# DLRM-style embedding lookup, pairwise dot-product interaction, and three-layer MLP

A Trainium2 kernel in raw Bass, and a series of changes to it. Each change is traced through the code, then its result is given.

The batch of 2048 samples runs as 16 tiles of 128 in 4 laps, and two tiles make one of 8 chunks. The Pool queue gathers nineteen tables into `rows`, PE transposes them, and the other seven tables are looked up by one-hot matmuls whose one-hots the vector engine builds; ACT copies all of it into `emb`. PE forms Gram matrices of four samples at a time, ACT copies them to `gram`, and SP sends them through a DRAM scratch into `pairs`, and loads `x_mlp`, for each chunk. PE then runs seven MLP accumulations per chunk, alternating between `mlp_ps[0]` and `mlp_ps[1]`, and ACT drains each one with `take_acc`. `steps` and the cut tables give PE and ACT the same interleaving, and semaphore counts computed from the chunk, tile and item numbers order the engines.

## The inputs

The reference program's inputs, by name, type and shape:

~~~text
r_dense_features: float32 [2048, 128]
ids: int32 [2048, 26]
tbl_0: float32 [1250, 128]
tbl_1: float32 [1250, 128]
tbl_2: float32 [12500, 128]
tbl_3: float32 [12500, 128]
tbl_4: float32 [12500, 128]
tbl_5: float32 [12500, 128]
tbl_6: float32 [1250, 128]
tbl_7: float32 [1250, 128]
tbl_8: float32 [1000, 128]
tbl_9: float32 [1000, 128]
tbl_10: float32 [1000, 128]
tbl_11: float32 [125000, 128]
tbl_12: float32 [1250, 128]
tbl_13: float32 [1000, 128]
tbl_14: float32 [1250, 128]
tbl_15: float32 [1250, 128]
tbl_16: float32 [12500, 128]
tbl_17: float32 [12500, 128]
tbl_18: float32 [1250, 128]
tbl_19: float32 [1000, 128]
tbl_20: float32 [12500, 128]
tbl_21: float32 [1000, 128]
tbl_22: float32 [12500, 128]
tbl_23: float32 [1250, 128]
tbl_24: float32 [1250, 128]
tbl_25: float32 [1250, 128]
W_top1: float32 [607, 512]
b_top1: float32 [512]
W_top2: float32 [512, 256]
b_top2: float32 [256]
W_top3: float32 [256, 1]
~~~

## The kernel

This version passes the check below.

~~~python
import numpy as np
import concourse.bass as bass
from concourse import mybir
from contextlib import ExitStack
F32 = mybir.dt.float32
F32R = mybir.dt.float32r
I32 = mybir.dt.int32
ACT = mybir.ActivationFunctionType
ALU = mybir.AluOpType
BATCH, DIM, TABLES = 2048, 128, 26
FEATURES = TABLES + 1
HID1, HID2 = 512, 256
PAIRS = FEATURES * (FEATURES - 1) // 2
P = 128
TILE, CHUNK_TILES, LAP_TILES = P, 2, 4
TILES = BATCH // TILE
CHUNK = TILE * CHUNK_TILES
CHUNKS = BATCH // CHUNK
LAPS = TILES // LAP_TILES
MEMBERS, GROUPS = 4, TILE // 4
CHUNK_GROUPS = GROUPS * CHUNK_TILES
GROUP_COLS = MEMBERS * FEATURES
BATCH_GROUPS = 4
GRAM_BATCHES = GROUPS // BATCH_GROUPS
PART_ROWS = 125
TURNS = [([8, 9], 8), ([10, 13], 8), ([19, 21], 8), ([0], 10)]
PICKED = [f for of_turn, _ in TURNS for f in of_turn]
PARTS_OF = {f: parts for of_turn, parts in TURNS for f in of_turn}
GATHERED = [f for f in range(TABLES) if f not in PICKED]
PLACE = {f: 1 + n for n, f in enumerate(GATHERED + PICKED)}
UNIT = 4
UNITS = [GATHERED[n:n + UNIT] for n in range(0, len(GATHERED), UNIT)]
NU = len(UNITS)
NT = len(TURNS)
MOST = max(len(of_turn) for of_turn, _ in TURNS)
PICK_ITEMS = [(turn, part) for turn, (_, parts) in enumerate(TURNS) for part in range(parts)]
PICKS = len(PICK_ITEMS)
PICK_END = [sum(parts for _, parts in TURNS[:turn + 1]) for turn in range(NT)]
PART_KINDS = sorted(set(PARTS_OF.values()))
RING = 3
PART_AT = {f: sum(PARTS_OF[g] for g in PICKED[:n]) for n, f in enumerate(PICKED)}
ALL_PARTS = sum(PARTS_OF[f] for f in PICKED)
SHIFTS = (FEATURES - 1) // 2
PAIR_TILES = 3
PAIR_F = FEATURES // PAIR_TILES
PAIR_ROWS = SHIFTS * PAIR_F
WRAP_F = FEATURES - SHIFTS
H1_TILES, H2_TILES = HID1 // P, HID2 // P
ACCS = H1_TILES + H2_TILES + 1
LAST_K = [PAIR_TILES] * H1_TILES + [H1_TILES - 1] * H2_TILES + [H2_TILES - 1]
MLP_ITEMS = [(acc, k) for acc in range(ACCS) for k in range(LAST_K[acc] + 1)]
FIRST_CUTS = dict(pick=[0, 7, 14, 21, 28, PICKS])
SECOND_CUTS = dict(gram=[0, 4, 8, 8, 8, GRAM_BATCHES], pick=[0, 4, 11, 18, 26, PICKS])
ODD_CUTS = dict(gram=[0, 1, 2, 4, 6, GRAM_BATCHES], pick=[0, 7, 14, 21, 28, PICKS])
EVEN_CUTS = dict(gram=[0, 3, 6, 8, 8, GRAM_BATCHES], mlp=[0, 4, 8, 12, 19, len(MLP_ITEMS)])
LAST_CUTS = dict(gram=[0, 2, 4, 6, 8, GRAM_BATCHES], mlp=[0, 0, 4, 11, 18, len(MLP_ITEMS)])
def merge(*lists):
    keyed = [((n + 0.5) / len(x), i, v) for i, x in enumerate(lists) for n, v in enumerate(x)]
    return [v for _, _, v in sorted(keyed, key=lambda k: k[:2])]
def events(t, j, u):
    cuts = (FIRST_CUTS if t == 0 else SECOND_CUTS if t == 1 else LAST_CUTS if t == TILES - 1
            else ODD_CUTS if j % 2 else EVEN_CUTS)
    items = dict(gram=range(GRAM_BATCHES), pick=range(PICKS), mlp=MLP_ITEMS)
    return [("unit", u)] + merge(*([(kind, n) for n in items[kind][at[u]:at[u + 1]]] for kind, at in cuts.items()))
def steps(emit, lap, tiles):
    for j in tiles:
        t = LAP_TILES * lap + j if isinstance(lap, int) else None
        for u in range(NU):
            for kind, which in events(t, j, u):
                if kind != "mlp" or t != 2:
                    emit(kind, which, lap, j)
def gram_tile(lap, j):
    return (lap, j - 1) if j else (lap - 1, LAP_TILES - 1)
def mlp_chunk(lap, j):
    return 2 * lap + (j + 1) // 2 - 2
def pick_chunk(lap, j):
    return 2 * lap + (j + 1) // 2, (j + 1) // 2 % 2
def build(nc, ids, picked_ids, x_t, tables, w_pairs, w_dense_a, w_dense_b, b1, w2, b2, w3, eye, row_of, out):
    ids_t = ids.rearrange("(t p) f -> t p f", p=P)
    picked_ids_c = picked_ids.rearrange("n (c m) -> c n m", m=CHUNK)
    x_tiles = x_t.rearrange("d (t p) -> t d p", p=TILE)
    x_chunks = x_t.rearrange("d (c n) -> c d n", n=CHUNK)
    out_v = out.rearrange("(c j s q) o -> c o s j q", j=CHUNK_TILES, s=MEMBERS, q=GROUPS)
    scratch = nc.dram_tensor("gram_scratch", [2, FEATURES + SHIFTS, FEATURES, MEMBERS, CHUNK_GROUPS], F32).ap()
    with ExitStack() as ctx:
        def sb(name, shape, dt=F32):
            return ctx.enter_context(nc.sbuf_tensor(name, shape, dt))
        def pb(name):
            return ctx.enter_context(nc.psum_tensor(name, [P, 512], F32))
        def sem(name):
            return ctx.enter_context(nc.semaphore(name))
        index = sb("index", [P, LAP_TILES, TABLES], I32)
        rows = sb("rows", [P, 2, len(GATHERED), DIM])
        x_tile = sb("x_tile", [P, 2, TILE])
        emb = sb("emb", [P, LAP_TILES, GROUPS, MEMBERS, FEATURES])
        halves = sb("halves", [PART_ROWS, 2, ALL_PARTS * DIM], F32R)
        row_sb = sb("row_sb", [PART_ROWS, len(PART_KINDS), max(PART_KINDS)])
        picked_ids_sb = sb("picked_ids_sb", [PART_ROWS, len(PICKED), CHUNK], I32)
        one_hot = sb("one_hot", [PART_ROWS, RING, MOST * CHUNK], F32R)
        gram = sb("gram", [GROUP_COLS, GROUP_COLS, CHUNK_GROUPS])
        pairs = sb("pairs", [PAIR_ROWS, PAIR_TILES, MEMBERS, CHUNK_GROUPS])
        x_mlp = sb("x_mlp", [P, CHUNK])
        pair_halves = sb("pair_halves", [PAIR_ROWS, 2, PAIR_TILES, CHUNK], F32R)
        wp_halves = sb("wp_halves", [PAIR_ROWS, 2, PAIR_TILES, HID1], F32R)
        wx_sb = sb("wx_sb", [P, HID1])
        w2_sb = sb("w2_sb", [P, H1_TILES, HID2])
        w3_sb = sb("w3_sb", [P, H2_TILES])
        b1_sb = sb("b1_sb", [P, H1_TILES])
        b2_sb = sb("b2_sb", [P, H2_TILES])
        eye_sb = sb("eye_sb", [P, P])
        h1 = sb("h1", [P, H1_TILES, CHUNK])
        h2 = sb("h2", [P, H2_TILES, CHUNK])
        y_row = h2[0:1, 0, :]
        spare = emb[:, 1:4].rearrange("p j q s f -> p (j q s f)")
        raw_tables = [spare[0:PART_ROWS, PART_AT[f] * DIM:(PART_AT[f] + PARTS_OF[f]) * DIM] for f in PICKED]
        wxb_sb = spare[:, ALL_PARTS * DIM:ALL_PARTS * DIM + HID1]
        wp_at = ALL_PARTS * DIM + HID1
        wp_sb = spare[0:PAIR_ROWS, wp_at:wp_at + PAIR_TILES * HID1].rearrange("r (k n) -> r k n", k=PAIR_TILES)
        unit_ps = [pb(f"unit_ps{i}") for i in range(2)]
        gram_ps = [pb(f"gram_ps{i}") for i in range(2)]
        mlp_ps = [pb(f"mlp_ps{i}") for i in range(2)]
        turn_ps = [pb(f"turn_ps{i}") for i in range(2)]
        index_in = [sem(f"index_in{i}") for i in range(LAP_TILES)]
        x_in = [sem(f"x_in{i}") for i in range(2)]
        picked_in = [sem(f"picked_in{i}") for i in range(NT)]
        gathered = [[sem(f"gathered{i}_{u}") for u in range(NU)] for i in range(2)]
        table_in = [sem(f"table_in{n}") for n in range(len(PICKED))]
        high_split, low_split = sem("high_split"), sem("low_split")
        weights_in, row_in, eye_in = sem("weights_in"), sem("row_in"), sem("eye_in")
        dense_summed = sem("dense_summed")
        x_placed = sem("x_placed")
        unit_ready, unit_taken = sem("unit_ready"), sem("unit_taken")
        one_hot_ready, one_hot_used, turn_taken = sem("one_hot_ready"), sem("one_hot_used"), sem("turn_taken")
        gram_ready, gram_taken = sem("gram_ready"), sem("gram_taken")
        scratch_out = sem("scratch_out")
        x_mlp_in, pairs_in = sem("x_mlp_in"), [sem(f"pairs_in{k}") for k in range(PAIR_TILES)]
        wp_split, pairs_high_split, pairs_split = sem("wp_split"), sem("pairs_high_split"), sem("pairs_split")
        mlp_ready = sem("mlp_ready")
        h1_taken, h2_taken, y_taken, y_out = sem("h1_taken"), sem("h2_taken"), sem("y_taken"), sem("y_out")
        gram_left = sem("gram_left")
        units_opened, loads_opened = sem("units_opened"), sem("loads_opened")
        WEIGHT_DMAS, SCRATCH_DMAS = 7, 2 * MEMBERS
        def emb_place(j, place, n):
            return emb[:, j, :, :, place:place + n].rearrange("d q s f -> d f s q")
        def number(lap, j):
            return LAP_TILES * lap + j
        def table_half(half, n):
            at = PART_AT[PICKED[n]] * DIM
            return halves[:, half, at:at + PARTS_OF[PICKED[n]] * DIM]
        def early(lap, j, tiles):
            return isinstance(lap, int) and number(lap, j) < tiles
        block = ctx.enter_context(nc.Block())
        @block.sync
        def _(sp):
            def load_index(lap, j):
                t = number(lap, j)
                if not early(lap, j, LAP_TILES):
                    sp.wait_ge(unit_ready, NU * (t - LAP_TILES + 1))
                    sp.sem_inc(loads_opened, 1)
                sp.dma_start(index[:, j, :], ids_t[t]).then_inc(index_in[j], 16)
            def load_x(lap, j):
                t = number(lap, j)
                if not early(lap, j, 2):
                    sp.wait_ge(x_placed, t - 1)
                    sp.sem_inc(loads_opened, 1)
                sp.dma_start(x_tile[:, j % 2, :], x_tiles[t]).then_inc(x_in[j % 2], 16)
            def load_picked_ids(c):
                if not (isinstance(c, int) and c == 0):
                    sp.wait_ge(one_hot_ready, PICKS * c)
                    sp.sem_inc(loads_opened, 1)
                for turn, (of_turn, _) in enumerate(TURNS):
                    n0 = PICKED.index(of_turn[0])
                    n1 = n0 + len(of_turn)
                    sp.dma_start(picked_ids_sb[:, n0:n1, :], picked_ids_c[c][n0:n1].unsqueeze(0).broadcast_to(
                        [PART_ROWS, n1 - n0, CHUNK])).then_inc(picked_in[turn], 16)
            def bounce(c, i):
                sp.wait_ge(gram_taken, GRAM_BATCHES * CHUNK_TILES * (c + 1))
                sp.sem_inc(loads_opened, 1)
                for s in range(MEMBERS):
                    r = FEATURES * s
                    own = gram[r:r + FEATURES, r:r + FEATURES, :]
                    wrapped = gram[r:r + SHIFTS, r + WRAP_F:r + FEATURES, :]
                    sp.dma_start(scratch[i, 0:FEATURES, :, s, :], own).then_inc(scratch_out, 16)
                    sp.dma_start(scratch[i, FEATURES:FEATURES + SHIFTS, WRAP_F:, s, :],
                                 wrapped).then_inc(scratch_out, 16)
                sp.wait_ge(h1_taken, H1_TILES * c + 1)
                sp.sem_inc(loads_opened, 1)
                sp.dma_start(x_mlp[:, :], x_chunks[c]).then_inc(x_mlp_in, 16)
                sp.wait_ge(scratch_out, 16 * SCRATCH_DMAS * (c + 1))
                sp.sem_inc(gram_left, 1)
                row = FEATURES * MEMBERS * CHUNK_GROUPS
                for k in range(PAIR_TILES):
                    first = scratch[i, 1 + PAIR_F * k, PAIR_F * k, 0, :]
                    src = bass.AP(tensor=first.tensor, offset=first.offset,
                                  ap=[[row, SHIFTS], [row + MEMBERS * CHUNK_GROUPS, PAIR_F],
                                      [1, MEMBERS * CHUNK_GROUPS]])
                    sp.dma_start(pairs[:, k].rearrange("r s g -> r (s g)"), src).then_inc(pairs_in[k], 16)
                for k in range(PAIR_TILES):
                    sp.wait_ge(pairs_in[k], 16 * (c + 1))
                sp.sem_inc(loads_opened, 1)
            load_index(0, 0)
            load_x(0, 0)
            load_picked_ids(0)
            for n, f in enumerate(PICKED):
                sp.dma_start(raw_tables[n], tables[f].rearrange("(p r) d -> p (r d)", r=PARTS_OF[f])
                             ).then_inc(table_in[n], 16)
                if n == 0:
                    sp.dma_start(eye_sb[:, :], eye).then_inc(eye_in, 16)
                    load_index(0, 1)
                    load_x(0, 1)
            load_index(0, 2)
            load_index(0, 3)
            load_picked_ids(1)
            load_x(0, 2)
            load_x(0, 3)
            with sp.Fori(1, LAPS) as lap:
                load_index(lap, 0)
                load_index(lap, 1)
                load_picked_ids(2 * lap)
                bounce(2 * lap - 2, 0)
                load_x(lap, 0)
                load_x(lap, 1)
                load_index(lap, 2)
                load_index(lap, 3)
                load_picked_ids(2 * lap + 1)
                bounce(2 * lap - 1, 1)
                load_x(lap, 2)
                load_x(lap, 3)
            bounce(CHUNKS - 2, 0)
            bounce(CHUNKS - 1, 1)
        @block.gpsimd
        def _(pool):
            def gather_tile(lap, j):
                i = j % 2
                pool.wait_ge(index_in[j], 16 * (lap + 1))
                pool.sem_inc(units_opened, 1)
                for u, unit in enumerate(UNITS):
                    if not early(lap, j, 2):
                        pool.wait_ge(unit_ready, NU * (number(lap, j) - 2) + u + 1)
                        pool.sem_inc(units_opened, 1)
                    for f in unit:
                        nc.gpsimd.indirect_dma_start(
                            out=rows[:, i, PLACE[f] - 1, :], out_offset=None, in_=tables[f],
                            in_offset=bass.IndirectOffsetOnAxis(ap=index[:, j, f:f + 1], axis=0),
                        ).then_inc(gathered[i][u], 16)
            for j in range(LAP_TILES):
                gather_tile(0, j)
            with pool.Fori(1, LAPS) as lap:
                for j in range(LAP_TILES):
                    gather_tile(lap, j)
        def mlp_operands(acc, k):
            if acc < H1_TILES:
                m = slice(acc * P, (acc + 1) * P)
                if k == 0:
                    return [(wx_sb[:, m], x_mlp[:, :].rearrange("d (j s q) -> d s j q", j=CHUNK_TILES, s=MEMBERS))]
                w_high, w_low = wp_halves[:, 0, k - 1, m], wp_halves[:, 1, k - 1, m]
                high, low = pair_halves[:, 0, k - 1, :], pair_halves[:, 1, k - 1, :]
                return [(w_high, high), (w_high, low), (w_low, high)]
            if acc < H1_TILES + H2_TILES:
                m = acc - H1_TILES
                return [(w2_sb[:, k, m * P:(m + 1) * P], h1[:, k, :])]
            return [(w3_sb[:, k:k + 1], h2[:, k, :])]
        @block.tensor
        def _(pe):
            def unit(lap, j, u):
                i, n = j % 2, NU * number(lap, j) + u
                pe.wait_ge(gathered[i][u], 16 * len(UNITS[u]) * (2 * lap + j // 2 + 1))
                if not (isinstance(lap, int) and n < 2):
                    pe.wait_ge(unit_taken, n - 1)
                for a, f in enumerate(UNITS[u]):
                    last = nc.tensor.transpose(unit_ps[(j + u) % 2][:, a * TILE:(a + 1) * TILE],
                                               rows[:, i, PLACE[f] - 1, :], eye_sb[:, :])
                last.then_inc(unit_ready, 1)
            def gram_batch(lap, j, b):
                if b == 0:
                    pe.wait_ge(unit_taken, NU * (number(lap, j) + 1))
                    pe.wait_ge(x_placed, number(lap, j) + 1)
                    pe.wait_ge(turn_taken, NT * (2 * lap + j // 2 + 1))
                n = GRAM_BATCHES * number(lap, j) + b
                if not (isinstance(lap, int) and n < 2):
                    pe.wait_ge(gram_taken, n - 1)
                for a in range(BATCH_GROUPS):
                    q = b * BATCH_GROUPS + a
                    group = emb[:, j, q, :, :].rearrange("d s f -> d (s f)")
                    last = nc.tensor.matmul(gram_ps[b % 2][0:GROUP_COLS, a * GROUP_COLS:(a + 1) * GROUP_COLS],
                                            group, group, start=True, stop=True)
                last.then_inc(gram_ready, 1)
            def pick(c, n):
                turn, part = PICK_ITEMS[n]
                of_turn, parts = TURNS[turn]
                if part == 0:
                    if isinstance(c, int) and c == 0:
                        pe.wait_ge(low_split, PICKED.index(of_turn[-1]) + 1)
                    if not (isinstance(c, int) and NT * c + turn < 2):
                        pe.wait_ge(turn_taken, NT * c + turn - 1)
                pe.wait_ge(one_hot_ready, PICKS * c + n + 1)
                for a, f in enumerate(of_turn):
                    at = (PART_AT[f] + part) * DIM
                    for half in range(2):
                        last = nc.tensor.matmul(
                            turn_ps[turn % 2][:, a * CHUNK:(a + 1) * CHUNK], halves[:, half, at:at + DIM],
                            one_hot[:, n % RING, a * CHUNK:(a + 1) * CHUNK],
                            start=(part == 0 and a == 0 and half == 0),
                            stop=(part == parts - 1 and a == len(of_turn) - 1 and half == 1),
                            skip_group_check=True)
                last.then_inc(one_hot_used, 1)
            def mlp_item(c, acc, k):
                if acc == 0 and k == 0:
                    pe.wait_ge(x_mlp_in, 16 * (c + 1))
                    pe.wait_ge(y_taken, c + 1)
                if acc == 0 and k > 0:
                    pe.wait_ge(pairs_split, PAIR_TILES * c + k)
                if acc == 1 and k == 0:
                    pe.wait_ge(h2_taken, H2_TILES * c + 1)
                if 2 <= acc < H1_TILES and k == 0:
                    pe.wait_ge(h1_taken, H1_TILES * c + acc)
                if acc == H1_TILES and k == 0:
                    pe.wait_ge(h1_taken, H1_TILES * (c + 1) + 1)
                if acc == ACCS - 1 and k == 0:
                    pe.wait_ge(h2_taken, H2_TILES * (c + 1) + 1)
                o = mlp_ps[acc % 2][0:(1 if acc == ACCS - 1 else P), 0:CHUNK]
                products = mlp_operands(acc, k)
                for n, (lhs, rhs) in enumerate(products):
                    last = nc.tensor.matmul(o, lhs, rhs, start=(k == 0 and n == 0),
                                            stop=(k == LAST_K[acc] and n == len(products) - 1))
                if k == LAST_K[acc]:
                    last.then_inc(mlp_ready, 1)
            def emit(kind, which, lap, j):
                if kind == "unit":
                    unit(lap, j, which)
                elif kind == "gram":
                    gram_batch(*gram_tile(lap, j), which)
                elif kind == "pick":
                    pick(pick_chunk(lap, j)[0], which)
                else:
                    mlp_item(mlp_chunk(lap, j), *which)
            pe.sem_inc(gram_ready, 1)
            pe.wait_ge(eye_in, 16)
            steps(emit, 0, range(3))
            pe.wait_ge(weights_in, 16 * WEIGHT_DMAS)
            pe.wait_ge(dense_summed, 1)
            pe.wait_ge(wp_split, 2)
            with pe.Fori(1, LAPS) as lap:
                steps(emit, lap - 1, [3])
                steps(emit, lap, range(3))
            steps(emit, LAPS - 1, [3])
            for b in range(GRAM_BATCHES):
                gram_batch(LAPS - 1, LAP_TILES - 1, b)
            for acc, k in MLP_ITEMS:
                mlp_item(CHUNKS - 1, acc, k)
        @block.scalar
        def _(act):
            for started, n in ((h1_taken, 1), (h2_taken, 1), (y_taken, 1), (y_out, 16)):
                act.sem_inc(started, n)
            act.dma_start(row_sb[:], row_of).then_inc(row_in, 16)
            def place_x(lap, j):
                t = number(lap, j)
                if not early(lap, j, 3):
                    act.wait_ge(gram_ready, GRAM_BATCHES * (t - 3) + 1)
                act.wait_ge(x_in[j % 2], 16 * (2 * lap + j // 2 + 1))
                nc.scalar.copy(emb_place(j, 0, 1)[:, 0],
                               x_tile[:, j % 2, :].rearrange("d (s q) -> d s q", s=MEMBERS)).then_inc(x_placed, 1)
            def take_unit(lap, j, u):
                act.wait_ge(unit_ready, NU * number(lap, j) + u + 1)
                n = len(UNITS[u])
                src = unit_ps[(j + u) % 2][:, 0:n * TILE].rearrange("d (f s q) -> d f s q", f=n, s=MEMBERS)
                nc.scalar.copy(emb_place(j, PLACE[UNITS[u][0]], n), src).then_inc(unit_taken, 1)
            def take_batch(lap, j, b):
                if b == 0 and j % 2 == 0 and not early(lap, j, 2):
                    act.wait_ge(gram_left, 2 * lap + j // 2)
                act.wait_ge(gram_ready, GRAM_BATCHES * number(lap, j) + b + 2)
                g0 = (j % 2) * GROUPS + b * BATCH_GROUPS
                src = gram_ps[b % 2][0:GROUP_COLS, 0:BATCH_GROUPS * GROUP_COLS].rearrange(
                    "r (q n) -> r n q", q=BATCH_GROUPS)
                nc.scalar.copy(gram[:, :, g0:g0 + BATCH_GROUPS], src).then_inc(gram_taken, 1)
            def take_turn(c, i, turn):
                of_turn, _ = TURNS[turn]
                act.wait_ge(one_hot_used, PICKS * c + PICK_END[turn])
                if isinstance(c, int) and c == 0 and turn == 0:
                    act.wait_ge(low_split, len(PICKED))
                if isinstance(c, int) and c == 1 and turn == 0:
                    act.wait_ge(dense_summed, 1)
                    act.wait_ge(wp_split, 2)
                if not (isinstance(c, int) and c < 2):
                    act.wait_ge(gram_ready, GRAM_BATCHES * CHUNK_TILES * (c - 1) + 1)
                for a in range(CHUNK_TILES):
                    src = turn_ps[turn % 2][:, 0:len(of_turn) * CHUNK].rearrange(
                        "d (f j s q) -> d f j s q", f=len(of_turn), j=CHUNK_TILES, s=MEMBERS)[:, :, a]
                    last = nc.scalar.copy(emb_place(CHUNK_TILES * i + a, PLACE[of_turn[0]], len(of_turn)), src)
                last.then_inc(turn_taken, 1)
            def take_acc(c, acc):
                act.wait_ge(mlp_ready, ACCS * c + acc + 1)
                if acc < H1_TILES:
                    nc.scalar.activation(h1[:, acc, :], mlp_ps[acc % 2][:, 0:CHUNK], ACT.Relu,
                                         bias=b1_sb[:, acc:acc + 1]).then_inc(h1_taken, 1)
                elif acc < ACCS - 1:
                    m = acc - H1_TILES
                    if m == 0:
                        act.wait_ge(y_out, 16 * (c + 1))
                    nc.scalar.activation(h2[:, m, :], mlp_ps[acc % 2][:, 0:CHUNK], ACT.Relu,
                                         bias=b2_sb[:, m:m + 1]).then_inc(h2_taken, 1)
                else:
                    nc.scalar.copy(y_row, mlp_ps[acc % 2][0:1, 0:CHUNK]).then_inc(y_taken, 1)
                    act.wait_ge(y_taken, c + 2)
                    act.dma_start(out_v[c], y_row.rearrange("o (s j q) -> o s j q", s=MEMBERS,
                                                                  j=CHUNK_TILES)).then_inc(y_out, 16)
            def emit(kind, which, lap, j):
                if kind == "unit":
                    if which == 0:
                        place_x(lap, j)
                    take_unit(lap, j, which)
                elif kind == "gram":
                    take_batch(*gram_tile(lap, j), which)
                elif kind == "pick" and which + 1 in PICK_END:
                    take_turn(*pick_chunk(lap, j), PICK_END.index(which + 1))
                elif kind == "mlp" and which[1] == LAST_K[which[0]]:
                    take_acc(mlp_chunk(lap, j), which[0])
            for n in range(len(PICKED)):
                act.wait_ge(table_in[n], 16)
                nc.scalar.copy(table_half(0, n), raw_tables[n]).then_inc(high_split, 1)
            for dst, src in ((wp_sb, w_pairs), (wx_sb[:], w_dense_a), (wxb_sb, w_dense_b), (w2_sb[:], w2),
                             (w3_sb[:], w3), (b1_sb[:], b1), (b2_sb[:], b2)):
                act.dma_start(dst, src).then_inc(weights_in, 16)
            steps(emit, 0, range(3))
            act.wait_ge(weights_in, 16 * WEIGHT_DMAS)
            with act.Fori(1, LAPS) as lap:
                steps(emit, lap - 1, [3])
                steps(emit, lap, range(3))
            steps(emit, LAPS - 1, [3])
            for b in range(GRAM_BATCHES):
                take_batch(LAPS - 1, LAP_TILES - 1, b)
            for acc in range(ACCS):
                take_acc(CHUNKS - 1, acc)
            act.wait_ge(y_out, 16 * (CHUNKS + 1))
        @block.vector
        def _(dve):
            def build_one_hots(c, picks=range(PICKS)):
                for n in picks:
                    turn, part = PICK_ITEMS[n]
                    of_turn, parts = TURNS[turn]
                    if part == 0:
                        dve.wait_ge(picked_in[turn], 16 * (c + 1))
                    if n >= RING:
                        dve.wait_ge(one_hot_used, PICKS * c + n + 1 - RING)
                    elif not (isinstance(c, int) and c == 0):
                        dve.wait_ge(one_hot_used, PICKS * (c - 1) + max(range(n, PICKS, RING)) + 1)
                    n0 = PICKED.index(of_turn[0])
                    n1 = n0 + len(of_turn)
                    kind = PART_KINDS.index(parts)
                    nc.vector.tensor_scalar(
                        one_hot[:, n % RING, 0:(n1 - n0) * CHUNK],
                        picked_ids_sb[:, n0:n1, :].rearrange("p a m -> p (a m)"),
                        row_sb[:, kind, part:part + 1], None, ALU.is_equal).then_inc(one_hot_ready, 1)
            def split_tables(start, end):
                for n in range(start, end):
                    dve.wait_ge(high_split, n + 1)
                    nc.vector.tensor_tensor(table_half(1, n), raw_tables[n], table_half(0, n).bitcast(F32),
                                            ALU.subtract).then_inc(low_split, 1)
            def split_pairs(c):
                dve.wait_ge(h1_taken, H1_TILES * c + 1)
                for k in range(PAIR_TILES):
                    whole = pairs[:, k].rearrange("r s g -> r (s g)")
                    dve.wait_ge(pairs_in[k], 16 * (c + 1))
                    nc.vector.tensor_copy(pair_halves[:, 0, k, :], whole).then_inc(pairs_high_split, 1)
                    dve.wait_ge(pairs_high_split, PAIR_TILES * c + k + 1)
                    nc.vector.tensor_tensor(pair_halves[:, 1, k, :], whole, pair_halves[:, 0, k, :].bitcast(F32),
                                            ALU.subtract).then_inc(pairs_split, 1)
            dve.wait_ge(row_in, 16)
            build_one_hots(0, range(RING))
            split_tables(0, 2)
            build_one_hots(0, range(RING, PICK_END[0]))
            split_tables(2, 4)
            build_one_hots(0, range(PICK_END[0], PICK_END[1]))
            split_tables(4, len(PICKED))
            build_one_hots(0, range(PICK_END[1], PICKS))
            dve.wait_ge(weights_in, 16 * WEIGHT_DMAS)
            nc.vector.tensor_tensor(wx_sb[:, :], wx_sb[:, :], wxb_sb, ALU.add).then_inc(dense_summed, 1)
            nc.vector.tensor_copy(wp_halves[:, 0], wp_sb).then_inc(wp_split, 1)
            dve.wait_ge(wp_split, 1)
            nc.vector.tensor_tensor(wp_halves[:, 1], wp_sb, wp_halves[:, 0].bitcast(F32),
                                    ALU.subtract).then_inc(wp_split, 1)
            build_one_hots(1)
            with dve.Fori(2, CHUNKS) as c:
                build_one_hots(c)
                split_pairs(c - 2)
            split_pairs(CHUNKS - 2)
            split_pairs(CHUNKS - 1)
def pair_rows():
    feature_at = [0] + [1 + f for f in GATHERED + PICKED]
    index = {}
    for i in range(FEATURES):
        for j in range(i + 1, FEATURES):
            index[i, j] = len(index)
    found = np.zeros((PAIR_ROWS, PAIR_TILES), np.int64)
    for k in range(PAIR_TILES):
        for d in range(SHIFTS):
            for n in range(PAIR_F):
                f = PAIR_F * k + n
                a, b = feature_at[f], feature_at[(f + d + 1) % FEATURES]
                found[d * PAIR_F + n, k] = index[min(a, b), max(a, b)]
    return found
def kernel(**inputs):
    import concourse.bacc as bacc
    from concourse.bass_utils import run_bass_kernel_spmd
    a = {k: np.ascontiguousarray(v) for k, v in inputs.items()}
    w1 = a["W_top1"]
    row_of = np.zeros((PART_ROWS, len(PART_KINDS), max(PART_KINDS)), np.float32)
    for kind, parts in enumerate(PART_KINDS):
        row_of[:, kind, :parts] = np.arange(PART_ROWS * parts).reshape(PART_ROWS, parts)
    arrays = {
        "ids": a["ids"],
        "picked_ids": np.ascontiguousarray(a["ids"][:, PICKED].T),
        "x_t": np.ascontiguousarray(a["r_dense_features"].T),
        "w_pairs": np.ascontiguousarray(w1[DIM:DIM + PAIRS][pair_rows()]),
        "w_dense_a": np.ascontiguousarray(w1[:DIM]),
        "w_dense_b": np.ascontiguousarray(w1[DIM + PAIRS:]),
        "b1": np.ascontiguousarray(a["b_top1"].reshape(H1_TILES, P).T),
        "w2": np.ascontiguousarray(a["W_top2"].reshape(H1_TILES, P, HID2).transpose(1, 0, 2)),
        "b2": np.ascontiguousarray(a["b_top2"].reshape(H2_TILES, P).T),
        "w3": np.ascontiguousarray(a["W_top3"].reshape(H2_TILES, P).T),
        "eye": np.eye(P, dtype=np.float32),
        "row_of": row_of,
    }
    for f in range(TABLES):
        arrays[f"tbl_{f}"] = a[f"tbl_{f}"]
    nc = bacc.Bacc("TRN2", target_bir_lowering=False, num_devices=1)
    ap = {k: nc.dram_tensor(k, v.shape, mybir.dt.from_np(v.dtype), kind="ExternalInput").ap()
          for k, v in arrays.items()}
    out = nc.dram_tensor("y", (BATCH, 1), F32, kind="ExternalOutput").ap()
    build(nc, ap["ids"], ap["picked_ids"], ap["x_t"], [ap[f"tbl_{f}"] for f in range(TABLES)], ap["w_pairs"], ap["w_dense_a"],
          ap["w_dense_b"], ap["b1"], ap["w2"], ap["b2"], ap["w3"], ap["eye"], ap["row_of"], out)
    r = run_bass_kernel_spmd(nc, [arrays], core_ids=[0])
    return r.results[0]["y"]
~~~

## The check

Each version is built for the chip and then run in the instruction-level simulator with its race detector on. The run must end, and the outputs must be finite and agree with the reference within bounds. A version can fail by a data race (a PSUM bank conflict among them), a semaphore race, a deadlock, NaN or inf, wrong values, a read of memory that it has not written, or a refusal by the build. The simulator fills memory that was never written with NaN and refuses most reads of bytes that still belong to an earlier tile.

## Change 1, to the kernel above

~~~diff
--- before.py
+++ after.py
@@ -72,7 +72,7 @@
 def gram_tile(lap, j):
     return (lap, j - 1) if j else (lap - 1, LAP_TILES - 1)
 def mlp_chunk(lap, j):
-    return 2 * lap + (j + 1) // 2 - 2
+    return 2 * lap + j // 2 - 2
 def pick_chunk(lap, j):
     return 2 * lap + (j + 1) // 2, (j + 1) // 2 % 2
 def build(nc, ids, picked_ids, x_t, tables, w_pairs, w_dense_a, w_dense_b, b1, w2, b2, w3, eye, row_of, out):
~~~

The rounding in `mlp_chunk` changes from `(j + 1) // 2` to `j // 2`, for both the tensor and the scalar engine. Two things are to be checked: whether every chunk from 0 to `CHUNKS - 1` is named exactly once by the MLP events and the closing loops, and whether `x_mlp` and `pair_halves` hold the named chunk whenever `mlp_item` reads them.

With `j // 2`, `j == 0` still names `2 * lap - 2` and `j == 2` names `2 * lap - 1`, so laps 1 to 3 cover chunks 0 to 5. `LAST_CUTS` runs all 26 items at tile 15, where `mlp_chunk(3, 3)` is now 6 + 1 - 2 = 5. Both closing loops name only chunk 7. Chunk 5 runs twice, chunk 6 never, and `out_v[6]` is left unwritten.

`x_mlp` is a single buffer. During tile 14, ACT takes chunk 5's four `h1` accumulators, bringing `h1_taken` to 1 + 24 = 25, and tile 13's batches bring `gram_taken` to 112. These are the two waits ahead of the load in `bounce(6, 0)`, so SP issues the load of `x_chunks[6]` into `x_mlp`, which takes `x_mlp_in` from 96 to 112.

At tile 15 PE enters `mlp_item(5, 0, 0)` again. It waits `x_mlp_in` for 16 * 6 = 96 and `y_taken` for 6, both reached earlier. Nothing makes this matmul wait for 112, so it reads `x_mlp` unordered against the load: a data race. The repeated chunk's later items and the missing output follow this first read.

Verdict: it fails with a data race.

Result: the version failed with a data race.

~~~text
RaceCondition: Single-core race (core 0)
READ(x_mlp) without proper synchronization with prior op WRITE(x_mlp) that updates x_mlp_in to 112, but this READ only waited on x_mlp_in >= 96. The prior op is SDMA packets on HWDGE queue of SP (qSPDynamicHW) engines 0,1,2,3,4,5,6,7,8,9,10,11,12,13,14,15 (#152 on engine 0).
Prior Instruction I-303 :  SP DMACopy out=[dt.float32@x_mlp_set:[[256, 128], [1, 256]]] in=[dt.float32@x_t_set+1536:[[2048, 128], [1, 256]]] queue=qSPDynamicHW mode=Copy oob_is_err=True cce_op=AluOpType.bypass single_packet=False ant_dge_precooked=True  update:S[x_mlp_in]+=16
[cut]
~~~

## Change 2, to the kernel above

~~~diff
--- before.py
+++ after.py
@@ -49,17 +49,21 @@
 ACCS = H1_TILES + H2_TILES + 1
 LAST_K = [PAIR_TILES] * H1_TILES + [H1_TILES - 1] * H2_TILES + [H2_TILES - 1]
 MLP_ITEMS = [(acc, k) for acc in range(ACCS) for k in range(LAST_K[acc] + 1)]
+SHIFTED = 24
 FIRST_CUTS = dict(pick=[0, 7, 14, 21, 28, PICKS])
 SECOND_CUTS = dict(gram=[0, 4, 8, 8, 8, GRAM_BATCHES], pick=[0, 4, 11, 18, 26, PICKS])
-ODD_CUTS = dict(gram=[0, 1, 2, 4, 6, GRAM_BATCHES], pick=[0, 7, 14, 21, 28, PICKS])
-EVEN_CUTS = dict(gram=[0, 3, 6, 8, 8, GRAM_BATCHES], mlp=[0, 4, 8, 12, 19, len(MLP_ITEMS)])
-LAST_CUTS = dict(gram=[0, 2, 4, 6, 8, GRAM_BATCHES], mlp=[0, 0, 4, 11, 18, len(MLP_ITEMS)])
+LATER_CUTS = [dict(gram=[0, 1, 3, 4, 6, GRAM_BATCHES], mlp=[0, 5, 10, 15, 20, SHIFTED]),
+              dict(gram=[0, 0, 0, 2, 5, GRAM_BATCHES], pick=[0, 6, 13, 20, 27, PICKS],
+                   mlp=[SHIFTED] + [len(MLP_ITEMS)] * 5),
+              dict(gram=[0, 1, 3, 4, 6, GRAM_BATCHES], mlp=[0, 5, 10, 15, 20, len(MLP_ITEMS)]),
+              dict(gram=[0, 0, 0, 2, 5, GRAM_BATCHES], pick=[0, 6, 13, 20, 27, PICKS])]
+LAST_CUTS = dict(gram=[0, 0, 2, 6, 8, GRAM_BATCHES])
 def merge(*lists):
     keyed = [((n + 0.5) / len(x), i, v) for i, x in enumerate(lists) for n, v in enumerate(x)]
     return [v for _, _, v in sorted(keyed, key=lambda k: k[:2])]
 def events(t, j, u):
     cuts = (FIRST_CUTS if t == 0 else SECOND_CUTS if t == 1 else LAST_CUTS if t == TILES - 1
-            else ODD_CUTS if j % 2 else EVEN_CUTS)
+            else LATER_CUTS[j])
     items = dict(gram=range(GRAM_BATCHES), pick=range(PICKS), mlp=MLP_ITEMS)
     return [("unit", u)] + merge(*([(kind, n) for n in items[kind][at[u]:at[u + 1]]] for kind, at in cuts.items()))
 def steps(emit, lap, tiles):
@@ -72,7 +76,7 @@
 def gram_tile(lap, j):
     return (lap, j - 1) if j else (lap - 1, LAP_TILES - 1)
 def mlp_chunk(lap, j):
-    return 2 * lap + (j + 1) // 2 - 2
+    return 2 * lap + j // 2 - 2
 def pick_chunk(lap, j):
     return 2 * lap + (j + 1) // 2, (j + 1) // 2 % 2
 def build(nc, ids, picked_ids, x_t, tables, w_pairs, w_dense_a, w_dense_b, b1, w2, b2, w3, eye, row_of, out):
@@ -346,8 +350,9 @@
             steps(emit, LAPS - 1, [3])
             for b in range(GRAM_BATCHES):
                 gram_batch(LAPS - 1, LAP_TILES - 1, b)
-            for acc, k in MLP_ITEMS:
-                mlp_item(CHUNKS - 1, acc, k)
+            for c in (CHUNKS - 2, CHUNKS - 1):
+                for acc, k in MLP_ITEMS:
+                    mlp_item(c, acc, k)
         @block.scalar
         def _(act):
             for started, n in ((h1_taken, 1), (h2_taken, 1), (y_taken, 1), (y_out, 16)):
~~~

The cut tables are redrawn per tile position, the last two MLP items of an even chunk move to `j == 1`, `mlp_chunk` rounds down, and PE's closing loop covers two chunks. Two things are to be checked: whether every accumulation PE closes has one `take_acc` on the scalar engine, and whether the `gram` and `pick` cuts keep each wait on `gram_left` and `turn_taken` satisfiable.

In laps 1 to 3 PE runs 24 items of chunk `2 * lap - 2` at `j == 0`, its last two at `j == 1`, and 26 items of `2 * lap - 1` at `j == 2`: chunks 0 to 5. Its closing loop adds 6 and 7, making 56 accumulations. ACT follows the same events, but its closing loop is still `take_acc(CHUNKS - 1, acc)`: 49 calls. Chunk 6's seven accumulations have no taker.

The other cuts hold. `take_batch(3, 2, 0)` needs `gram_left` 7 from `bounce(6, 0)`, which waits `h1_taken` 25, reached with chunk 5 at tile 14. Chunk 7's 34 picks finish at tile 13, before tile 14's Gram awaits `turn_taken`.

The circle closes after the loops, with `mlp_ready` 42 and `h1_taken` 25. PE issues chunk 6's accumulators 0 and 1, raising `mlp_ready` to 44. Accumulator 2 waits `H1_TILES * c + acc` = 26 on `h1_taken`. ACT, past its batches, waits in `take_acc(7, 0)` for `mlp_ready` 50. Only ACT can raise `h1_taken` and only PE `mlp_ready`, so both stay parked.

Verdict: it deadlocks.

Result: the version deadlocked.

~~~text
DeadlockException: Deadlock detected!
simulate(): machine quiescent with 44 timeline(s) still parked — deadlock:
  core 0 I-2641: parked on DeviceAcquire { device: Engine { engine: PE, component: WAIT_STAGE }, role: OTHER, parts: DeviceParts { mask: 65535, mode: 0 } }
  core 0 I-2641: parked on SemWait { wait: SyncWait { sync_type: semaphore, id: 150, ant_name: Some("h1_taken"), wait_mode: sem_ge_imm, wait_value: Some(26), wait_reg: None }, receive_overhead_ns: 29 }
  core 0 I-2642: parked on DeviceAcquire { device: Engine { engine: PE, component: WAIT_STAGE }, role: OTHER, parts: DeviceParts { mask: 65535, mode: 0 } }
  core 0 I-2643: parked on DeviceAcquire { device: Engine { engine: PE, component: WAIT_STAGE }, role: OTHER, parts: DeviceParts { mask: 65535, mode: 0 } }
[cut]
~~~

## Change 3, to the kernel above

~~~diff
--- before.py
+++ after.py
@@ -49,17 +49,21 @@
 ACCS = H1_TILES + H2_TILES + 1
 LAST_K = [PAIR_TILES] * H1_TILES + [H1_TILES - 1] * H2_TILES + [H2_TILES - 1]
 MLP_ITEMS = [(acc, k) for acc in range(ACCS) for k in range(LAST_K[acc] + 1)]
+SHIFTED = 24
 FIRST_CUTS = dict(pick=[0, 7, 14, 21, 28, PICKS])
 SECOND_CUTS = dict(gram=[0, 4, 8, 8, 8, GRAM_BATCHES], pick=[0, 4, 11, 18, 26, PICKS])
-ODD_CUTS = dict(gram=[0, 1, 2, 4, 6, GRAM_BATCHES], pick=[0, 7, 14, 21, 28, PICKS])
-EVEN_CUTS = dict(gram=[0, 3, 6, 8, 8, GRAM_BATCHES], mlp=[0, 4, 8, 12, 19, len(MLP_ITEMS)])
-LAST_CUTS = dict(gram=[0, 2, 4, 6, 8, GRAM_BATCHES], mlp=[0, 0, 4, 11, 18, len(MLP_ITEMS)])
+LATER_CUTS = [dict(gram=[0, 1, 3, 4, 6, GRAM_BATCHES], mlp=[0, 5, 10, 15, 20, SHIFTED]),
+              dict(gram=[0, 0, 0, 2, 5, GRAM_BATCHES], pick=[0, 6, 13, 20, 27, PICKS],
+                   mlp=[SHIFTED] + [len(MLP_ITEMS)] * 5),
+              dict(gram=[0, 1, 3, 4, 6, GRAM_BATCHES], mlp=[0, 5, 10, 15, 20, len(MLP_ITEMS)]),
+              dict(gram=[0, 0, 0, 2, 5, GRAM_BATCHES], pick=[0, 6, 13, 20, 27, PICKS])]
+LAST_CUTS = dict(gram=[0, 0, 2, 6, 8, GRAM_BATCHES])
 def merge(*lists):
     keyed = [((n + 0.5) / len(x), i, v) for i, x in enumerate(lists) for n, v in enumerate(x)]
     return [v for _, _, v in sorted(keyed, key=lambda k: k[:2])]
 def events(t, j, u):
     cuts = (FIRST_CUTS if t == 0 else SECOND_CUTS if t == 1 else LAST_CUTS if t == TILES - 1
-            else ODD_CUTS if j % 2 else EVEN_CUTS)
+            else LATER_CUTS[j])
     items = dict(gram=range(GRAM_BATCHES), pick=range(PICKS), mlp=MLP_ITEMS)
     return [("unit", u)] + merge(*([(kind, n) for n in items[kind][at[u]:at[u + 1]]] for kind, at in cuts.items()))
 def steps(emit, lap, tiles):
@@ -72,7 +76,7 @@
 def gram_tile(lap, j):
     return (lap, j - 1) if j else (lap - 1, LAP_TILES - 1)
 def mlp_chunk(lap, j):
-    return 2 * lap + (j + 1) // 2 - 2
+    return 2 * lap + j // 2 - 2
 def pick_chunk(lap, j):
     return 2 * lap + (j + 1) // 2, (j + 1) // 2 % 2
 def build(nc, ids, picked_ids, x_t, tables, w_pairs, w_dense_a, w_dense_b, b1, w2, b2, w3, eye, row_of, out):
@@ -346,8 +350,9 @@
             steps(emit, LAPS - 1, [3])
             for b in range(GRAM_BATCHES):
                 gram_batch(LAPS - 1, LAP_TILES - 1, b)
-            for acc, k in MLP_ITEMS:
-                mlp_item(CHUNKS - 1, acc, k)
+            for c in (CHUNKS - 2, CHUNKS - 1):
+                for acc, k in MLP_ITEMS:
+                    mlp_item(c, acc, k)
         @block.scalar
         def _(act):
             for started, n in ((h1_taken, 1), (h2_taken, 1), (y_taken, 1), (y_out, 16)):
@@ -429,8 +434,9 @@
             steps(emit, LAPS - 1, [3])
             for b in range(GRAM_BATCHES):
                 take_batch(LAPS - 1, LAP_TILES - 1, b)
-            for acc in range(ACCS):
-                take_acc(CHUNKS - 1, acc)
+            for c in (CHUNKS - 2, CHUNKS - 1):
+                for acc in range(ACCS):
+                    take_acc(c, acc)
             act.wait_ge(y_out, 16 * (CHUNKS + 1))
         @block.vector
         def _(dve):
~~~

The cut tables are redrawn per tile position, an even chunk's items from `SHIFTED` on move to `j == 1`, `mlp_chunk` rounds down, and both the PE and scalar closing loops cover two chunks. Two things are to be checked: whether `mlp_item` and `take_acc` visit each chunk's accumulators once in the same order, and whether `take_batch` can pass its `gram_left` wait given what `bounce` needs from `h1_taken`.

At `j == 0` both engines handle items 0 to 23, accumulators 0 to 5 of chunk `2 * lap - 2`. At `j == 1`, `j // 2` is 0, so items 24 and 25 finish accumulator 6 of that chunk; its `h2_taken` wait of `2 * c + 3` is met by takes at `j == 0`. `j == 2` runs all 26 items of `2 * lap - 1`. `t != 2` drops tile 2's items, and `LATER_CUTS[3]` and `LAST_CUTS` hold none. Laps 1 to 3 thus give chunks 0 to 5 and both closing loops give 6 and 7: 56 accumulations, 56 takes, one order.

`take_batch(lap, 0, 0)` at `j == 1` needs `gram_left` `2 * lap`, from the `bounce` of chunk `2 * lap - 1`. That waits `h1_taken` `8 * lap - 3` and `gram_taken` `32 * lap`, both reached at `j == 0`. `take_batch(lap, 2, 0)` at `j == 3` needs `2 * lap + 1`; its `bounce` waits `h1_taken` `8 * lap + 1`, reached at `j == 2`, or by the initial 1 in lap 0. `bounce(7, 1)` waits 29, which closing chunk 6 supplies. Each wait looks backwards.

Verdict: it passes the check.

Result: the version passed the check.

## Change 4, on top of change 3

~~~diff
--- before.py
+++ after.py
@@ -76,7 +76,7 @@
 def gram_tile(lap, j):
     return (lap, j - 1) if j else (lap - 1, LAP_TILES - 1)
 def mlp_chunk(lap, j):
-    return 2 * lap + j // 2 - 2
+    return 2 * lap + (j + 1) // 2 - 2
 def pick_chunk(lap, j):
     return 2 * lap + (j + 1) // 2, (j + 1) // 2 % 2
 def build(nc, ids, picked_ids, x_t, tables, w_pairs, w_dense_a, w_dense_b, b1, w2, b2, w3, eye, row_of, out):
~~~

The rounding in `mlp_chunk` goes back from `j // 2` to `(j + 1) // 2`, while `LATER_CUTS` keeps the items from `SHIFTED` on at `j == 1`. Two things are to be checked: whether the items at `j == 1` get the same chunk as those at `j == 0`, and whether the `h2_taken` wait of accumulator `ACCS - 1` can be met by work issued earlier.

`LATER_CUTS[0]` gives `j == 0` items 0 to 23, and `mlp_chunk(lap, 0)` is `2 * lap - 2`. `LATER_CUTS[1]` gives `j == 1` items 24 and 25, accumulator 6, and `mlp_chunk(lap, 1)` is now `2 * lap + 1 - 2`. In lap 1 the first six accumulators belong to chunk 0, while accumulator 6 is issued for chunk 1. The two tiles disagree.

Accumulator `ACCS - 1` of chunk 1 waits `H2_TILES * (c + 1) + 1` = 5 on `h2_taken`. That count starts at 1, and chunk 0's accumulators 4 and 5 bring it to 3. Chunk 1's accumulators 4 and 5 are emitted at `j == 2`, behind this item in PE's own program.

In tile 5 PE transposes unit 0, issues picks 0 and 1 of chunk 3, then stops at this wait. ACT takes unit 0 and enters `take_acc(1, 6)`, which waits `mlp_ready` for 7 + 6 + 1 = 14; six accumulations have closed, so it reads 6. Only ACT raises `h2_taken`, from takes after this point; only PE raises `mlp_ready`. Both engines wait on each other: a deadlock.

Verdict: it deadlocks.

Result: the version deadlocked.

~~~text
DeadlockException: Deadlock detected!
simulate(): machine quiescent with 11 timeline(s) still parked — deadlock:
  Core 0: ACT waits for PE, PE waits for ACT.
  The program has branches, so an instruction said to be still to come may never run.
  Core 0: ACT is stuck at I-3101 (TensorCopy, kernel.py:408): mlp_ready (Sem149) is 6 and must be >= 14. PE I-1835 (Matmult, kernel.py:328) adds 1 on each pass of its loop, and PE is stuck in that loop at I-2008; 27 more instructions would add to it.
  Core 0: PE is stuck at I-2008 (Matmult, kernel.py:328): h2_taken (Sem151) is 3 and must be >= 5. ACT I-3062 (Activation, kernel.py:405) adds 1 on each pass of its loop, and ACT is stuck in that loop at I-3101; 7 more instructions would add to it.
[cut]
~~~

## Change 5, on top of change 3

~~~diff
--- before.py
+++ after.py
@@ -49,21 +49,17 @@
 ACCS = H1_TILES + H2_TILES + 1
 LAST_K = [PAIR_TILES] * H1_TILES + [H1_TILES - 1] * H2_TILES + [H2_TILES - 1]
 MLP_ITEMS = [(acc, k) for acc in range(ACCS) for k in range(LAST_K[acc] + 1)]
-SHIFTED = 24
 FIRST_CUTS = dict(pick=[0, 7, 14, 21, 28, PICKS])
 SECOND_CUTS = dict(gram=[0, 4, 8, 8, 8, GRAM_BATCHES], pick=[0, 4, 11, 18, 26, PICKS])
-LATER_CUTS = [dict(gram=[0, 1, 3, 4, 6, GRAM_BATCHES], mlp=[0, 5, 10, 15, 20, SHIFTED]),
-              dict(gram=[0, 0, 0, 2, 5, GRAM_BATCHES], pick=[0, 6, 13, 20, 27, PICKS],
-                   mlp=[SHIFTED] + [len(MLP_ITEMS)] * 5),
-              dict(gram=[0, 1, 3, 4, 6, GRAM_BATCHES], mlp=[0, 5, 10, 15, 20, len(MLP_ITEMS)]),
-              dict(gram=[0, 0, 0, 2, 5, GRAM_BATCHES], pick=[0, 6, 13, 20, 27, PICKS])]
-LAST_CUTS = dict(gram=[0, 0, 2, 6, 8, GRAM_BATCHES])
+ODD_CUTS = dict(gram=[0, 0, 0, 2, 5, 8], pick=[0, 6, 13, 20, 27, PICKS])
+EVEN_CUTS = dict(gram=[0, 1, 3, 4, 6, 8], mlp=[0, 5, 10, 15, 20, 26])
+LAST_CUTS = dict(gram=[0, 0, 2, 6, 8, 8])
 def merge(*lists):
     keyed = [((n + 0.5) / len(x), i, v) for i, x in enumerate(lists) for n, v in enumerate(x)]
     return [v for _, _, v in sorted(keyed, key=lambda k: k[:2])]
 def events(t, j, u):
     cuts = (FIRST_CUTS if t == 0 else SECOND_CUTS if t == 1 else LAST_CUTS if t == TILES - 1
-            else LATER_CUTS[j])
+            else ODD_CUTS if j % 2 else EVEN_CUTS)
     items = dict(gram=range(GRAM_BATCHES), pick=range(PICKS), mlp=MLP_ITEMS)
     return [("unit", u)] + merge(*([(kind, n) for n in items[kind][at[u]:at[u + 1]]] for kind, at in cuts.items()))
 def steps(emit, lap, tiles):
~~~

`LATER_CUTS` and `SHIFTED` give way to `ODD_CUTS` and `EVEN_CUTS`, so that all 26 MLP items of each chunk from 0 to 5 run within one even tile; `LAST_CUTS` keeps its values. Two things are to be checked: whether the literal end points 8 and 26 cover every gram batch and MLP item once, and whether `mlp_chunk` with the two closing loops names each chunk once.

`GRAM_BATCHES` is 32 // 4 = 8, and `MLP_ITEMS` has 6 * 4 + 2 = 26 entries. The Gram cuts rise from 0 to 8: `ODD_CUTS` hands out 0, 0, 2, 3, 3 batches per unit, `EVEN_CUTS` 1, 2, 1, 2, 2, `LAST_CUTS` 0, 2, 4, 2, 0. The MLP cuts hand out 5, 5, 5, 5, 6, so each item occurs once. The last slice holds accumulators 5 and 6; PE's `h2_taken` wait of `2 * c + 3` for accumulator 6 is met because ACT takes accumulator 5 at item 23, before items 24 and 25.

In `steps`, MLP items occur only at even `j`, where `mlp_chunk` gives `2 * lap - 2` and `2 * lap - 1`. `t != 2` removes tile 2's, and `LAST_CUTS` has none. Laps 1 to 3 name chunks 0 to 5, and both closing loops name 6 and 7, so `mlp_ready` `ACCS * c + acc + 1` marks the same accumulation on PE and ACT. `bounce(7, 1)` needs `h1_taken` 29, supplied by closing chunk 6, whose own load needs only 25, reached with chunk 5. No wait depends on later work.

Verdict: it passes the check.

Result: the version passed the check.

## Change 6, to the kernel above

~~~diff
--- before.py
+++ after.py
@@ -346,8 +346,9 @@
             steps(emit, LAPS - 1, [3])
             for b in range(GRAM_BATCHES):
                 gram_batch(LAPS - 1, LAP_TILES - 1, b)
-            for acc, k in MLP_ITEMS:
-                mlp_item(CHUNKS - 1, acc, k)
+            for c in (CHUNKS - 2, CHUNKS - 1):
+                for acc, k in MLP_ITEMS:
+                    mlp_item(c, acc, k)
         @block.scalar
         def _(act):
             for started, n in ((h1_taken, 1), (h2_taken, 1), (y_taken, 1), (y_out, 16)):
~~~

PE's closing loop now issues all `MLP_ITEMS` for chunk `CHUNKS - 2` and then for `CHUNKS - 1`, where it issued only the last chunk's. Two things are to be checked: whether each accumulation that increments `mlp_ready` corresponds to one `take_acc` on the scalar engine, and whether `x_mlp`, `pair_halves` and `h1` hold chunk `CHUNKS - 2` while PE's closing loop reads them for it.

`LAST_CUTS` carries 26 MLP items at tile 15, where `mlp_chunk(3, 3)` is 6, so PE has already issued chunk 6 and `mlp_ready` is 49. The closing loop issues it again before chunk 7: 63 accumulations against 56 `take_acc` calls. The repeat's accumulator 0 raises `mlp_ready` to 50, which `take_acc(7, 0)` accepts as its own and reads `mlp_ps[0]`.

The repeat's waits, `y_taken` 7, `h2_taken` 13 and `h1_taken` 26, are met by the first run, which left 8, 15 and 29. PE passes accumulator 1 and writes accumulator 2 into `mlp_ps[0]` without awaiting that read. ACT is ordered only behind accumulator 0, so a PE write and an ACT read share a bank unordered. The Trainium skill's "PSUM — Partial Sum Buffer" page calls this a collision error with wrong read data.

`x_mlp` is unprotected too: `bounce(7, 1)` waits only `gram_taken` 128 and `h1_taken` 29 before its load, which can overwrite what the repeat reads. That comes later, since SP first issues eight scratch transfers, while ACT's read directly follows the copy that makes `gram_taken` 128.

Verdict: it fails with a data race.

Result: the version failed with a data race.

~~~text
PsumBankConflict: PSUM bank conflict (core 0): Activation READ(mlp_ps0) and the earlier PE WRITE(mlp_ps0) both use PSUM bank 4, partitions 0-31, and nothing orders them: the earlier instruction is PE instruction #2121 and engine Activation is only synchronized with PE instructions through #2104. Two engines may not access one 2048-byte PSUM bank within the same 32-partition quadrant at the same time, reads included and whether or not their bytes overlap (here partitions 0-127 on PE and 0-127 on Activation): the bank is one single-ported RAM per partition and the hardware does not arbitrate. On trn2 the NEFF runs to completion and NRT reports TRAINIUM_NC_ERROR_TYPE_PSUM_COLLISION (NRT_EXEC_COMPLETED_WITH_ERR, code 1004), a colliding read can return corrupted data and a colliding Activation or DVE write is mostly dropped; measured for every pairing of a PE write, an Activation read or write and a DVE read or write in one block, clean across quadrants and across banks. Order the two with a semaphore wait, or put them on different banks. (neuron-cc's scheduler fences such pairs, in a pass concourse does not run; Tile serializes the accesses to each PSUM bank.)
[cut]
~~~

## Change 7, on top of change 5

~~~diff
--- before.py
+++ after.py
@@ -346,9 +346,8 @@
             steps(emit, LAPS - 1, [3])
             for b in range(GRAM_BATCHES):
                 gram_batch(LAPS - 1, LAP_TILES - 1, b)
-            for c in (CHUNKS - 2, CHUNKS - 1):
-                for acc, k in MLP_ITEMS:
-                    mlp_item(c, acc, k)
+            for acc, k in MLP_ITEMS:
+                mlp_item(CHUNKS - 1, acc, k)
         @block.scalar
         def _(act):
             for started, n in ((h1_taken, 1), (h2_taken, 1), (y_taken, 1), (y_out, 16)):
~~~

PE's closing loop goes back to issuing `MLP_ITEMS` for chunk `CHUNKS - 1` alone, while the cut tables and the scalar engine's closing loop stay as they are. Two things are to be checked: whether PE issues chunk `CHUNKS - 2` somewhere for the scalar engine's `take_acc`, and whether the `h1_taken` count that `bounce(CHUNKS - 1, 1)` waits for is reached without help from that `bounce`.

`EVEN_CUTS` puts all 26 MLP items on `j == 0` and `j == 2`, which in laps 1 to 3 name chunks 0 to 5. `LAST_CUTS` holds no MLP items, and PE's closing loop names only `CHUNKS - 1`. PE therefore never issues chunk 6. ACT's closing loop still begins with `take_acc(6, 0)`, which waits `mlp_ready` for 7 * 6 + 1 = 43, while six chunks have raised it to 42.

`h1_taken` starts at 1 and gains four per chunk, so it stands at 25. `bounce(7, 1)` passes `gram_taken` 128, since ACT's last batches precede its takes, then waits `H1_TILES * c + 1` = 29 before loading `x_mlp`. Without that load `x_mlp_in` stays at 7 * 16 = 112.

PE's next accumulation is `mlp_item(7, 0, 0)`, and its first wait is `x_mlp_in` 128. PE waits for SP's load, SP waits for four more `h1_taken` from ACT, and ACT waits for one more `mlp_ready` from PE. The circle is closed, so the program deadlocks. The second fault, chunk 7's accumulations answering chunk 6's counts, is never reached.

Verdict: it deadlocks.

Result: the version deadlocked.

~~~text
DeadlockException: Deadlock detected!
simulate(): machine quiescent with 9 timeline(s) still parked — deadlock:
  Core 0: ACT waits for PE, PE waits for SP, SP waits for ACT.
  The program has branches, so an instruction said to be still to come may never run.
  Core 0: ACT is stuck at I-3284 (Activation, kernel.py:394): mlp_ready (Sem149) is 42 and must be >= 43. PE I-2628 (Matmult, kernel.py:324) would add 1, but comes 10 instructions after I-2615, where PE is stuck; 6 more instructions would add to it.
  Core 0: PE is stuck at I-2615 (EventSemaphore, just before kernel.py:324): x_mlp_in (Sem142) is 112 and must be >= 128. SP I-325 (DMACopy, kernel.py:188) would add 16, but comes 1 instruction after I-324, where SP is stuck.
[cut]
~~~
